# A change to a kernel

A Trainium2 kernel in Tile for eight cores. Each change is traced through the code before it is run; then its result is given, and at the end why.

## The inputs

From the reference program:

~~~python
kernel_name = 'mk_xattn_ffn_d1_seqx_r4_4917d7'
~~~

The reference program's inputs, by name, type and shape, before any split over the cores:

~~~text
x: bfloat16 [16, 256, 256]
ctx_768: bfloat16 [16, 256, 192]
L0_xattn_w_q: bfloat16 [256, 1024]
L0_xattn_w_k: bfloat16 [192, 1024]
L0_xattn_w_v: bfloat16 [192, 1024]
L0_xattn_w_o: bfloat16 [1024, 256]
L0_xattn_b_o: bfloat16 [256]
L0_ffn_router_w: bfloat16 [256, 8]
L0_ffn_router_b: bfloat16 [8]
L0_ffn_w1: bfloat16 [8, 256, 1024]
L0_ffn_b1: bfloat16 [8, 1024]
L0_ffn_w2: bfloat16 [8, 1024, 256]
L0_ffn_b2: bfloat16 [8, 256]
~~~

## The kernel

This version passes the check below.

~~~python
import concourse.bass as bass
from concourse import mybir
from concourse.alu_op_type import AluOpType as A
from concourse.bass import IndirectOffsetOnAxis
AF = mybir.ActivationFunctionType
AX = mybir.AxisListType
BF = mybir.dt.bfloat16
F32 = mybir.dt.float32
U32 = mybir.dt.uint32
CORES = ("core_a", "core_b", "hbm")
NT = 4
NSL = 5
ROW = 136
EPS = 1e-5
BIG = 65536.0
EXT = 272
CR = 1.5 * 2.0 ** 30
def input_shard_spec():
    return {
        "x": (CORES, None, None),
        "ctx_768": (CORES, None, None),
        "L0_ffn_w1": (CORES, None, None),
        "L0_ffn_b1": (CORES, None),
        "L0_ffn_w2": (CORES, None, None),
        "L0_ffn_b2": (CORES, None),
    }
def kernel(tc, ins, outs):
    nc = tc.nc
    out = outs[0]
    V, S, P, T = nc.vector, nc.scalar, nc.gpsimd, nc.tensor
    with (
        tc.sbuf_pool(name="const", bufs=1) as cp,
        tc.sbuf_pool(name="work", bufs=2) as wp,
        tc.sbuf_pool(name="prob", bufs=4) as pp,
        tc.psum_pool(name="ps_s", bufs=2) as ps_s,
        tc.psum_pool(name="ps_o", bufs=1) as ps_o,
        tc.psum_pool(name="ps_m", bufs=2) as ps_m,
        tc.tile_pool(name="dram", bufs=1, space=bass.MemoryType.DRAM) as dp,
    ):
        pid = V.partition_id()
        def load(eng, name, shape, src, dt=BF):
            t = cp.tile(shape, dt, name=name)
            eng.dma_start(out=t[:], in_=src)
            return t
        x_src = ins["x"].rearrange("b (t p) d -> p b t d", p=128)
        c_src = ins["ctx_768"].rearrange("b (t p) d -> p b t d", p=128)
        wk_src = ins["L0_xattn_w_k"].rearrange("(k p) n -> p k n", p=96)
        wv_src = ins["L0_xattn_w_v"].rearrange("(k p) n -> p k n", p=96)
        wq_src = ins["L0_xattn_w_q"].rearrange("(k p) n -> p k n", p=128)
        xt = [cp.tile([128, 2, 256], BF, name=f"xt{b}") for b in range(2)]
        ctx = [cp.tile([128, 2, 192], BF, name=f"ctx{b}") for b in range(2)]
        wk, wv, wq = [], [], []
        nc.sync.dma_start(out=xt[0][:], in_=x_src[:, 0])
        nc.scalar.dma_start(out=ctx[0][:], in_=c_src[:, 0])
        sl = [slice(h * 512, (h + 1) * 512) for h in range(2)]
        wk.append(load(nc.sync, "wk0", [96, 2, 512], wk_src[:, :, sl[0]]))
        wv.append(load(nc.scalar, "wv0", [96, 2, 512], wv_src[:, :, sl[0]]))
        wq.append(load(nc.sync, "wq0", [128, 2, 512], wq_src[:, :, sl[0]]))
        nc.sync.dma_start(out=xt[1][:], in_=x_src[:, 1])
        wv.append(load(nc.sync, "wv1", [96, 2, 512], wv_src[:, :, sl[1]]))
        nc.sync.dma_start(out=ctx[1][:], in_=c_src[:, 1])
        wk.append(load(nc.sync, "wk1", [96, 2, 512], wk_src[:, :, sl[1]]))
        wq.append(load(nc.sync, "wq1", [128, 2, 512], wq_src[:, :, sl[1]]))
        S.preload_act_table_set("natural_log_exp_and_others")
        epst = cp.tile([128, 1], F32, name="epst")
        V.memset(epst[:], EPS)
        mhalf = cp.tile([128, 1], F32, name="mhalf")
        P.memset(mhalf[:], -0.5)
        onesb = cp.tile([128, 128], BF, name="onesb")
        V.memset(onesb[:], 1.0)
        ident = cp.tile([128, 128], BF, name="ident")
        P.affine_select(out=ident[:], in_=onesb[:], pattern=[[-1, 128]], compare_op=A.is_equal,
                        fill=0.0, base=0, channel_multiplier=1)
        bo = load(nc.sync, "bo", [128, 256], ins["L0_xattn_b_o"][None, :].broadcast_to([128, 256]))
        rw = cp.tile([128, 2, 9], BF, name="rw")
        P.memset(rw[:, :, 8:9], 1.0)
        nc.sync.dma_start(out=rw[:, :, 0:8], in_=ins["L0_ffn_router_w"].rearrange("(k p) n -> p k n", p=128))
        boc = load(nc.sync, "boc", [128, 2], ins["L0_xattn_b_o"].rearrange("(k p) -> p k", p=128))
        rb = load(nc.sync, "rb", [128, 8], ins["L0_ffn_router_b"][None, :].broadcast_to([128, 8]))
        wo = cp.tile([128, 8, EXT], BF, name="wo")
        nc.sync.dma_start(out=wo[:, :, 0:256], in_=ins["L0_xattn_w_o"].rearrange("(k p) n -> p k n", p=128))
        bocb = cp.tile([128, 2, 128], BF, name="bocb")
        P.tensor_copy(bocb[:], boc[:, :, None].broadcast_to([128, 2, 128]))
        b1 = load(nc.sync, "b1", [128, 8], ins["L0_ffn_b1"].rearrange("o (m p) -> p (o m)", p=128))
        b2 = load(nc.sync, "b2", [1, 256], ins["L0_ffn_b2"][:, :])
        w1 = load(nc.sync, "w1", [128, 2, 1024], ins["L0_ffn_w1"].rearrange("o (k p) n -> p (o k) n", p=128))
        w2 = load(nc.sync, "w2", [128, 8, 256], ins["L0_ffn_w2"].rearrange("o (k p) n -> p (o k) n", p=128))
        def konst(name, shape, dt, pattern, base, cm):
            t = cp.tile(shape, dt, name=name)
            P.iota(t[:], pattern=pattern, base=base, channel_multiplier=cm, allow_small_or_imprecise_dtypes=True)
            return t
        mones = cp.tile([128, 128], BF, name="mones")
        P.memset(mones[:], -1.0)
        ntri = cp.tile([128, 128], BF, name="ntri")
        P.affine_select(out=ntri[:], in_=mones[:], pattern=[[-1, 128]], compare_op=A.is_gt,
                        fill=0.0, base=0, channel_multiplier=1)
        P.affine_select(out=ntri[:], in_=ntri[:], pattern=[[-1, 128]], compare_op=A.not_equal,
                        fill=-BIG, base=0, channel_multiplier=1)
        iota1 = konst("iota1", [128, 128, 8], BF, [[1, 128], [0, 8]], 1, 0)
        iotac = konst("iotac", [128, NSL], F32, [[128, NSL]], int(CR), 0)
        kinds = cp.tile([128, 32, 2], F32, name="kinds")
        for b in range(2):
            P.iota(kinds[:].rearrange("p (r b j) k -> p r b j k", b=2, j=2)[:, :, b, :, 0], pattern=[[256, 8], [128, 2]],
                   base=b * 2048 - 8192, channel_multiplier=0, allow_small_or_imprecise_dtypes=True)
        P.iota(kinds[:, :, 1], pattern=[[0, 32]], base=0, channel_multiplier=1, allow_small_or_imprecise_dtypes=True)
        ones32 = cp.tile([128, 32], F32, name="ones32")
        P.memset(ones32[:], 1.0)
        xs = cp.tile([128, NSL, ROW], F32, name="xs")
        P.memset(xs[:], 0.0)
        Yb = dp.tile([4096, 256], BF, name="Yb")
        b1f = cp.tile([128, 8], F32, name="b1f")
        P.tensor_copy(b1f[:], b1[:])
        xb = cp.tile([128, NT, EXT], F32, name="xb")
        def late():
            P.memset(xb[:, :, 264:EXT], 0.0)
            for b in range(2):
                P.tensor_tensor(xb[:, 2 * b:2 * b + 2, 0:256], xt[b][:], bo[:, None, :].broadcast_to([128, 2, 256]), A.add)
        def late_zero():
            zero = cp.tile([128, 2048], BF, name="zero")
            P.memset(zero[:], 0.0)
            for i in range(4):
                nc.gpsimd.dma_start(out=Yb[i * 1024:(i + 1) * 1024, :].rearrange("(p f) d -> p (f d)", p=128), in_=zero[:])
        rs1 = []
        def ln_stats(src, js, nm):
            n = len(js)
            st = cp.tile([128, n, 6], F32, name="st" + nm)
            mv = cp.tile([128, n, 2], F32, name="mv" + nm)
            for i, j in enumerate(js):
                V.bn_stats(st[:, i, :], src[:, j, 0:256])
            for i, j in enumerate(js):
                V.bn_aggr(mv[:, i, :], st[:, i, :])
            rs = cp.tile([128, n], F32, name="rs" + nm)
            if nm in ("x0", "r1"):
                lv = cp.tile([128, n], F32, name="lv" + nm)
                S.activation(lv[:], mv[:, :, 1], AF.Ln, bias=epst[:])
                S.activation(rs[:], lv[:], AF.Exp, scale=-0.5)
            else:
                P.tensor_tensor(rs[:], mv[:, :, 1], epst[:].broadcast_to([128, n]), A.add)
                last = P.tensor_tensor(rs[:], rs[:], mhalf[:].broadcast_to([128, n]), A.pow)
                if nm == "x1":
                    rs1.append(last.ins)
            return mv, rs
        cT = [cp.tile([96, 2, 256], BF, name=f"cT{b}") for b in range(2)]
        xT = [cp.tile([128, 2, 256], BF, name=f"xT{b}") for b in range(2)]
        def ctx_T(b):
            pc = ps_m.tile([128, 2, 256], BF, name="pc", tag="m")
            for k in range(2):
                for j in range(2):
                    T.transpose(pc[0:96, k, j * 128:(j + 1) * 128], ctx[b][:, j, k * 96:(k + 1) * 96], ident[:])
            (S.copy if b == 0 else V.tensor_copy)(cT[b][:], pc[0:96])
        def norm_x(b, st):
            mv, rs = st
            xh = cp.tile([128, 2, 256], BF, name=f"xh{b}")
            for j in range(2):
                V.tensor_scalar(xh[:, j, :], xt[b][:, j, :], mv[:, j, 0:1], rs[:, j:j + 1], A.subtract, A.mult)
            return xh
        def x_T(b, xh):
            pc = ps_m.tile([128, 2, 256], BF, name="pc", tag="m")
            for k in range(2):
                for j in range(2):
                    T.transpose(pc[:, k, j * 128:(j + 1) * 128], xh[:, j, k * 128:(k + 1) * 128], ident[:])
            V.tensor_copy(xT[b][:], pc[:])
        vv = cp.tile([128, NT, 1024], BF, name="vv")
        aT = cp.tile([128, 8, 512], BF, name="aT")
        ls = cp.tile([128, 16, 256], F32, name="ls")
        def warm(n):
            ps = ps_s.tile([128, 2, 2, 256], F32, name="ps", tag="s")
            for _ in range(n):
                T.matmul(ps[:, 0, 0, 0:128], onesb[:], onesb[:], start=True, stop=True)
        def proj0(w, inT, nm):
            pk = ps_s.tile([128, 2, 2, 256], F32, name="p0" + nm, tag="s")
            ts = []
            for hp in range(2):
                for k in range(2):
                    T.matmul(pk[:, hp, 0, :], w[0][:, k, hp * 128:(hp + 1) * 128], inT[:, k, :], start=(k == 0), stop=(k == 1))
            for hp in range(2):
                t = cp.tile([128, 256], BF, name=f"{nm}{hp}")
                (V.tensor_copy if nm == "q0" and hp == 0 else S.copy)(t[:], pk[:, hp, 0, :])
                ts.append(t[:])
            return ts
        def proj_qk(b, hp):
            h, c = hp // 4, slice((hp % 4) * 128, (hp % 4 + 1) * 128)
            pk = ps_m.tile([128, 2, 256], F32, name="pk", tag="m")
            for k in range(2):
                T.matmul(pk[:, 0, :], wk[h][:, k, c], cT[b][:, k, :], start=(k == 0), stop=(k == 1))
            for k in range(2):
                T.matmul(pk[:, 1, :], wq[h][:, k, c], xT[b][:, k, :], start=(k == 0), stop=(k == 1))
            kq = pp.tile([128, 2, 256], BF, name="kq")
            V.tensor_copy(kq[:], pk[:])
            return kq[:, 0, :], kq[:, 1, :]
        def proj_v(j, h):
            pv = ps_o.tile([128, 512], F32, name="pv", tag="o0")
            t = slice((j % 2) * 128, (j % 2 + 1) * 128)
            for k in range(2):
                T.matmul(pv[:], cT[j // 2][:, k, t], wv[h][:, k, :], start=(k == 0), stop=(k == 1))
            return lambda eng: eng(vv[:, j, h * 512:(h + 1) * 512], pv[:])
        def scores(kq):
            ps = ps_s.tile([128, 2, 2, 256], F32, name="ps", tag="s")
            for kt in range(2):
                for h in range(2):
                    r = slice(h * 64, (h + 1) * 64)
                    T.matmul(ps[:, h, kt, :], kq[0][r, kt * 128:(kt + 1) * 128], kq[1][r, :], start=True, stop=True)
            pT = pp.tile([128, 2, 2, 256], BF, name="pT")
            S.activation(pT[:].rearrange("p a b c -> p (a b c)"), ps[:].rearrange("p a b c -> p (a b c)"), AF.Exp, scale=0.125)
            return pT
        def attnv(s, pTs):
            b, hp0 = divmod(2 * s, 8)
            su = ps_o.tile([128, 2, 256], F32, name="su", tag="o0")
            av = ps_o.tile([128, 2, 256], F32, name="av", tag="o1")
            for i in range(2):
                for kt in range(2):
                    for h in range(2):
                        T.matmul(su[h * 64:(h + 1) * 64, i, :], onesb[:, 0:64], pTs[i][:, h, kt, :],
                                 start=(kt == 0), stop=(kt == 1))
            for i in range(2):
                for kt in range(2):
                    for h in range(2):
                        c = (2 * (hp0 + i) + h) * 64
                        T.matmul(av[h * 64:(h + 1) * 64, i, :], vv[:, 2 * b + kt, c:c + 64], pTs[i][:, h, kt, :],
                                 start=(kt == 0), stop=(kt == 1))
            l = ls[:, 2 * s:2 * s + 2, :]
            S.activation(l, su[:], AF.Ln)
            rc = wp.tile([128, 2, 256], F32, name="rc")
            S.activation(rc[:], l, AF.Exp, scale=-1.0)
            return lambda: V.tensor_tensor(aT[:, hp0:hp0 + 2, b * 256:(b + 1) * 256], av[:], rc[:], A.mult)
        x2 = cp.tile([128, NT, EXT], F32, name="x2")
        hx = cp.tile([128, NT, ROW], F32, name="hx")
        csn = cp.tile([128, 8], F32, name="csn")
        woT = cp.tile([128, 2, 1024], BF, name="woT")
        def wo_T(k):
            pc = ps_m.tile([128, 1024], BF, name="pc", tag="m")
            for hp in range(8):
                T.transpose(pc[:, hp * 128:(hp + 1) * 128], wo[:, hp, k * 128:(k + 1) * 128], ident[:])
            V.tensor_copy(woT[:, k, :], pc[:])
        def xraw_T(b):
            pc = ps_m.tile([128, 2, 256], BF, name="pc", tag="m")
            for k in range(2):
                for j in range(2):
                    T.transpose(pc[:, k, j * 128:(j + 1) * 128], xt[b][:, j, k * 128:(k + 1) * 128], ident[:])
            xr = cp.tile([128, 2, 256], BF, name=f"xr{b}")
            S.copy(xr[:], pc[:])
            return xr
        def router_weights(xrs):
            pb = ps_m.tile([128, 13, 9], F32, name="pb", tag="m")
            for hp in range(8):
                for k in range(2):
                    T.matmul(pb[:, hp, :], woT[:, k, hp * 128:(hp + 1) * 128], rw[:, k, :], start=(k == 0), stop=(k == 1))
            for k in range(2):
                T.matmul(pb[:, 8, :], onesb[:], rw[:, k, :], start=(k == 0), stop=(k == 1))
            for j in range(NT):
                for k in range(2):
                    T.matmul(pb[:, 9 + j, :], xrs[j // 2][:, k, (j % 2) * 128:(j % 2 + 1) * 128], rw[:, k, :], start=(k == 0), stop=False)
                for k in range(2):
                    T.matmul(pb[:, 9 + j, :], bocb[:, k, :], rw[:, k, :], start=False, stop=(k == 1))
            G = cp.tile([128, 13, 9], F32, name="G")
            V.tensor_copy(G[:], pb[:])
            P.tensor_scalar(csn[:], G[:, 8, 0:8], -1.0 / 256, None, A.mult)
            w8 = cp.tile([128, 13, 8], F32, name="w8")
            P.tensor_tensor(w8[:], G[:, :, 8:9].broadcast_to([128, 13, 8]), csn[:, None, :].broadcast_to([128, 13, 8]), A.mult)
            P.tensor_tensor(w8[:], w8[:], G[:, :, 0:8], A.add)
            P.tensor_copy(wo[:, :, 256:264], w8[:, 0:8, :])
            P.tensor_tensor(wo[:, :, 264:272], w8[:, 0:8, :], wo[:, :, 256:264], A.subtract)
            P.tensor_copy(xb[:, :, 256:264], w8[:, 9:13, :])
        def w_o(j, hps=range(8), pw=None):
            if pw is None:
                pw = ps_m.tile([128, EXT], F32, name="pw", tag="m")
            for hp in hps:
                T.matmul(pw[:], aT[:, hp, j * 128:(j + 1) * 128], wo[:, hp, :], start=(hp == 0), stop=(hp == 7))
            if hps[-1] == 7:
                V.tensor_tensor(x2[:, j, :], pw[:], xb[:, j, :], A.add)
            return pw
        sel = cp.tile([128, 8, NT], BF, name="sel")
        lgs = {}
        def select(b):
            js = (2 * b, 2 * b + 1)
            mv, rs = ln_stats(x2, js, f"r{b}")
            lg = cp.tile([128, 2, 8], F32, name=f"lg{b}")
            mx = cp.tile([128, 2, 8], F32, name=f"mx{b}")
            V.tensor_tensor(lg[:], x2[:, 2 * b:2 * b + 2, 256:264], x2[:, 2 * b:2 * b + 2, 264:272], A.add)
            for i in range(2):
                V.scalar_tensor_tensor(lg[:, i, :], lg[:, i, :], rs[:, i:i + 1], rb[:], A.mult, A.add)
            for i in range(2):
                V.max(mx[:, i, :], lg[:, i, :])
            V.tensor_tensor(sel[:, :, 2 * b:2 * b + 2].rearrange("p e j -> p j e"), lg[:], mx[:, :, 1:2].broadcast_to([128, 2, 8]), A.is_ge)
            lgs[b] = mv, rs, lg, mx
        def gates(b):
            mv, rs, lg, mx = lgs[b]
            dl = cp.tile([128, 2, 8], F32, name=f"dl{b}")
            V.tensor_tensor(dl[:], lg[:], mx[:, :, 0:1].broadcast_to([128, 2, 8]), A.subtract)
            ex = cp.tile([128, 2, 8], F32, name=f"ex{b}")
            last_exp = S.activation(ex[:], dl[:], AF.Exp)
            for i in range(2):
                (V if b else P).tensor_scalar(hx[:, 2 * b + i, 0:128].bitcast(BF), x2[:, 2 * b + i, 0:256], mv[:, i, 0:1], rs[:, i:i + 1], A.subtract, A.mult)
            sm = cp.tile([128, 2], F32, name=f"sm{b}")
            V.reduce_sum(sm[:], ex[:], axis=AX.X)
            rc4 = cp.tile([128, 2], F32, name=f"rc4{b}")
            V.reciprocal(rc4[:], sm[:])
            for i in range(2):
                V.tensor_scalar(hx[:, 2 * b + i, 128:136], ex[:, i, :], rc4[:, i:i + 1], None, A.mult)
            return last_exp
        X = dp.tile([4096, ROW], F32, name="X")
        M = cp.tile([128, 8, NT], BF, name="M")
        Yr = [cp.tile([128, 8, 2, 256], BF, name=f"Yr{b}") for b in range(2)]
        fin = [cp.tile([128, 2, 256], BF, name=f"fin{b}") for b in range(2)]
        every = [cp.tile([128, 8, 2, 256], BF, name=f"every{b}") for b in range(2)]
        shared = [t[:] for t in (M, X, *Yr, *every)]
        with tc.collective(replica_groups=[list(range(8))], shared_outs=shared, sems=8) as cc:
            def dispatch(b):
                n = cc.remote_dma_broadcast_einops(X[b * 2048:(b + 1) * 2048, :], hx[:, 2 * b:2 * b + 2, :], remote_sem=cc.sems[2 + b],
                                                   repeat="R p j f -> S (R j p) f")
                cc.wait_inc(cc.sems[2 + b], n, acquire=[X[:]])
            vjobs = [(1, 0), (0, 1), (1, 1), (2, 0), (3, 0), (2, 1), (3, 1), ()]
            ET = mybir.EngineType
            with tc.manual_schedule(engines={ET.PE, ET.Activation, ET.DVE}):
                warm(20)
                xh = norm_x(0, ln_stats(xt[0], range(2), "x0"))
                ctx_T(0)
                warm(6)
                x_T(0, xh)
                k0 = proj0(wk, cT[0], "k0")
                kqs = list(zip(k0, proj0(wq, xT[0], "q0")))
                proj_v(0, 0)(V.tensor_copy)
                pTs, xrs, pws, mult = {}, [], None, {}
                for s in range(8):
                    pTs[s] = [scores(kq) for kq in kqs]
                    if s > 1:
                        mult[s - 2]()
                    if vjobs[s]:
                        proj_v(*vjobs[s])(V.tensor_copy)
                    if s < 7:
                        b, hp = divmod(2 * s + 2, 8)
                        kqs = [proj_qk(b, hp), proj_qk(b, hp + 1)]
                    if s > 0:
                        mult[s - 1] = attnv(s - 1, pTs[s - 1])
                    if s == 0:
                        st = ln_stats(xt[1], range(2), "x1")
                    if s == 1:
                        ctx_T(1)
                        xh = norm_x(1, st)
                    if s == 2:
                        x_T(1, xh)
                    if s == 3:
                        with tc.issue_after(rs1[0]):
                            late()
                            late_zero()
                    if s in (3, 4):
                        wo_T(s - 3)
                        xrs.append(xraw_T(s - 3))
                    if s == 5:
                        router_weights(xrs)
                    if s == 6:
                        w_o(0)
                        w_o(1)
                    if s == 7:
                        select(0)
                        pws = [w_o(j, range(4)) for j in (2, 3)]
                        mult[6]()
                mult[7] = attnv(7, pTs[7])
                for j in (2, 3):
                    w_o(j, range(4, 6), pws[j - 2])
                mult[7]()
                for j in (2, 3):
                    w_o(j, range(6, 8), pws[j - 2])
                gates(0)
                select(1)
                n = cc.remote_dma_broadcast_einops(M[:], sel[:], remote_sem=cc.sems[0], rearrange="R p S j -> S p R j")
                cc.wait_inc(cc.sems[0], n, acquire=[M[:]])
                dispatch(0)
                last_exp = gates(1)
                dispatch(1)
            with tc.issue_after(last_exp.ins):
                S.preload_act_table(AF.Gelu)
            pp1 = ps_o.tile([128, 2, 32], F32, name="pp1", tag="o0")
            T.matmul(pp1[:, 1, :], onesb[:], M[:], start=True, stop=True)
            T.matmul(pp1[:, 0, :], ntri[:], M[:], start=True, stop=True)
            sc = cp.tile([128, 32], F32, name="sc")
            V.tensor_tensor_scan(sc[:], ones32[:], pp1[:, 1], 0.0, A.mult, A.add)
            w = cp.tile([128, 32], F32, name="w")
            V.tensor_tensor(w[:], sc[:], pp1[:, 0], A.add)
            t = cp.tile([128, 32], F32, name="t")
            V.tensor_scalar(t[:], w[:], BIG - 64.5, CR, A.add, A.add)
            t2 = cp.tile([128, 32], F32, name="t2")
            V.tensor_scalar(t2[:], t[:], CR, BIG, A.subtract, A.subtract)
            bb = cp.tile([128, 32], BF, name="bb")
            V.tensor_tensor(bb[:], w[:], t2[:], A.subtract)
            oha = cp.tile([128, 32, NSL], F32, name="oha")
            V.tensor_tensor(oha[:], t[:, :, None].broadcast_to([128, 32, NSL]), iotac[:, None, :].broadcast_to([128, 32, NSL]), A.is_equal)
            rhs = cp.tile([128, 32, 2, NSL], BF, name="rhs")
            for k in range(2):
                P.tensor_tensor(rhs[:, :, k, :], oha[:], kinds[:, :, k:k + 1].broadcast_to([128, 32, NSL]), A.mult)
            pi = ps_o.tile([128, 2, NSL], F32, name="pi", tag="o1")
            for q in range(4):
                ohb = cp.tile([128, 128, 8], BF, name=f"ohb{q}")
                V.tensor_tensor(ohb[:], iota1[:], bb[:, None, 8 * q:8 * q + 8].broadcast_to([128, 128, 8]), A.is_equal)
                for g in range(8):
                    T.matmul(pi[:], ohb[:, :, g], rhs[:, 8 * q + g], start=(q + g == 0), stop=(q + g == 10))
            r5 = cp.tile([128, 2, NSL], F32, name="r5")
            V.tensor_copy(r5[:], pi[:])
            idx = cp.tile([128, NSL], U32, name="idx")
            V.scalar_tensor_tensor(idx[:], r5[:, 0, :], 8192.0, r5[:, 1, :], A.add, A.add)
            for a in range(NSL):
                P.indirect_dma_start(out=xs[:, a, :], out_offset=None, in_=X[:, :],
                                     in_offset=IndirectOffsetOnAxis(ap=idx[:, a:a + 1], axis=0),
                                     bounds_check=4095, oob_is_err=False)
            xsT = cp.tile([128, 2, 640], BF, name="xsT")
            gate = cp.tile([128, NSL, 1], F32, name="gate")
            for a in range(NSL):
                pc = ps_m.tile([128, 2, 128], BF, name="pcs", tag="m")
                for k in range(2):
                    T.transpose(pc[:, k, :], xs[:, a, k * 64:(k + 1) * 64].bitcast(BF), ident[:])
                V.tensor_copy(xsT[:, :, a * 128:(a + 1) * 128], pc[:])
                V.tensor_copy(gate[:, a, :], xs[:, a, bass.ds(pid + 128, 1)])
            hT = cp.tile([128, 8, 640], BF, name="hT")
            ys = cp.tile([128, NSL, 256], BF, name="ys")
            for lo_, hi_ in ((0, 256), (256, 640)):
                for m in range(8):
                    ph = ps_s.tile([128, 512], F32, name="ph", tag="s")
                    for k in range(2):
                        T.matmul(ph[:, 0:hi_ - lo_], w1[:, k, m * 128:(m + 1) * 128], xsT[:, k, lo_:hi_], start=(k == 0), stop=(k == 1))
                    S.activation(hT[:, m, lo_:hi_], ph[:, 0:hi_ - lo_], AF.Gelu, bias=b1f[:, m:m + 1])
                for a in range(lo_ // 128, hi_ // 128):
                    py = ps_o.tile([128, 256], F32, name="py", tag=f"o{a % 2}")
                    T.matmul(py[:], onesb[0:1, :], b2[:], start=True, stop=False)
                    for m in range(8):
                        T.matmul(py[:], hT[:, m, a * 128:(a + 1) * 128], w2[:, m, :], start=False, stop=(m == 7))
                    V.tensor_scalar(ys[:, a, :], py[:], gate[:, a, :], None, A.mult)
                    st = P.indirect_dma_start(out=Yb[:, :], out_offset=IndirectOffsetOnAxis(ap=idx[:, a:a + 1], axis=0),
                                              in_=ys[:, a, :], in_offset=None, bounds_check=4095, oob_is_err=False)
                    if a > 0:
                        tc.declare_no_dep(st.ins, group="scatter", reason="the scatters write different rows")
                    tc.add_to_no_dep_group("scatter", st.ins)
            ns = [cc.remote_dma_broadcast_einops(Yr[b][:], Yb[b * 2048:(b + 1) * 2048, :], remote_sem=cc.sems[4 + b],
                                                 rearrange="R (S j p) f -> S p R j f", sizes={"j": 2, "p": 128}) for b in range(2)]
            for b in range(2):
                cc.wait_inc(cc.sems[4 + b], ns[b], acquire=[Yr[b][:]])
                pf = ps_m.tile([128, 512], F32, name="pf", tag="m")
                for r in range(8):
                    T.matmul(pf[:], ident[:], Yr[b][:, r].rearrange("p a b -> p (a b)"), start=(r == 0), stop=(r == 7))
                V.tensor_tensor(fin[b][:], pf[:].rearrange("p (a b) -> p a b", a=2), x2[:, 2 * b:2 * b + 2, 0:256], A.add)
                n = cc.remote_dma_broadcast_einops(every[b][:], fin[b][:], remote_sem=cc.sems[6 + b], repeat="R p j f -> S p R j f")
                cc.wait_inc(cc.sems[6 + b], n, acquire=[every[b][:]])
                for j in range(2):
                    (nc.sync if j == 0 else nc.scalar).dma_start(
                        out=out[:, :, :].rearrange("(r b) (j p) f -> b j p r f", b=2, p=128)[b, j], in_=every[b][:, :, j, :])
~~~

## The check

Each version is built for the chip and then run in the instruction-level simulator with its race detector on. The run must end, and the outputs must be finite and agree with the reference within bounds. A version can fail by a data race, a semaphore race, a deadlock, NaN or inf, wrong values, a read of memory that it has not written, or a refusal by the build. The simulator fills memory that was never written with NaN and refuses most reads of bytes that still belong to an earlier tile. Tile gives a tile its slot at its first write; tiles of one tag take their slots in the order in which the code first writes them, while other ready work may be reordered; a deadlock over slots is found when the kernel is built. The race detector takes semaphore waits and drains, with what follows from them, as order. Queue order serves between TensorE's matmuls and transposes, except in the row-tile case below; on another engine it does not order a compute instruction's write after an earlier compute instruction's read, whatever the distance. It also counts as data races, when nothing orders them, two engines on one PSUM bank and 32-partition quadrant, reads included; two matmuls from different row tiles of one tiling mode into one bank and quadrant; and two Pool instructions in which different Q7 cores both read or both write the same 16 partitions, the cores being counted from each operand's start partition. A wait on an engine's compute instruction covers its earlier compute instructions. Most reads of SBUF or PSUM bytes last written under another tensor's name are refused, padding included.

## Change 1, to the kernel above

~~~diff
--- before.py
+++ after.py
@@ -13,6 +13,7 @@
 ROW = 136
 EPS = 1e-5
 BIG = 65536.0
+LIMIT = 1e15
 EXT = 272
 CR = 1.5 * 2.0 ** 30
 def input_shard_spec():
@@ -32,6 +33,7 @@
         tc.sbuf_pool(name="const", bufs=1) as cp,
         tc.sbuf_pool(name="work", bufs=2) as wp,
         tc.sbuf_pool(name="prob", bufs=4) as pp,
+        tc.sbuf_pool(name="safe", bufs=1) as sp,
         tc.psum_pool(name="ps_s", bufs=2) as ps_s,
         tc.psum_pool(name="ps_o", bufs=1) as ps_o,
         tc.psum_pool(name="ps_m", bufs=2) as ps_m,
@@ -178,14 +180,14 @@
                 (V.tensor_copy if nm == "q0" and hp == 0 else S.copy)(t[:], pk[:, hp, 0, :])
                 ts.append(t[:])
             return ts
-        def proj_qk(b, hp):
+        def proj_qk(b, hp, pool=pp):
             h, c = hp // 4, slice((hp % 4) * 128, (hp % 4 + 1) * 128)
             pk = ps_m.tile([128, 2, 256], F32, name="pk", tag="m")
             for k in range(2):
                 T.matmul(pk[:, 0, :], wk[h][:, k, c], cT[b][:, k, :], start=(k == 0), stop=(k == 1))
             for k in range(2):
                 T.matmul(pk[:, 1, :], wq[h][:, k, c], xT[b][:, k, :], start=(k == 0), stop=(k == 1))
-            kq = pp.tile([128, 2, 256], BF, name="kq")
+            kq = pool.tile([128, 2, 256], BF, name="kq")
             V.tensor_copy(kq[:], pk[:])
             return kq[:, 0, :], kq[:, 1, :]
         def proj_v(j, h):
@@ -194,14 +196,16 @@
             for k in range(2):
                 T.matmul(pv[:], cT[j // 2][:, k, t], wv[h][:, k, :], start=(k == 0), stop=(k == 1))
             return lambda eng: eng(vv[:, j, h * 512:(h + 1) * 512], pv[:])
-        def scores(kq):
+        acc = cp.tile([128, 2, 12], F32, name="acc")
+        def scores(i, kq):
             ps = ps_s.tile([128, 2, 2, 256], F32, name="ps", tag="s")
             for kt in range(2):
                 for h in range(2):
                     r = slice(h * 64, (h + 1) * 64)
                     T.matmul(ps[:, h, kt, :], kq[0][r, kt * 128:(kt + 1) * 128], kq[1][r, :], start=True, stop=True)
             pT = pp.tile([128, 2, 2, 256], BF, name="pT")
-            S.activation(pT[:].rearrange("p a b c -> p (a b c)"), ps[:].rearrange("p a b c -> p (a b c)"), AF.Exp, scale=0.125)
+            S.activation(pT[:].rearrange("p a b c -> p (a b c)"), ps[:].rearrange("p a b c -> p (a b c)"), AF.Exp, scale=0.125,
+                         accum_out=acc[:, i // 8, i % 8:i % 8 + 1])
             return pT
         def attnv(s, pTs):
             b, hp0 = divmod(2 * s, 8)
@@ -221,8 +225,47 @@
             l = ls[:, 2 * s:2 * s + 2, :]
             S.activation(l, su[:], AF.Ln)
             rc = wp.tile([128, 2, 256], F32, name="rc")
-            S.activation(rc[:], l, AF.Exp, scale=-1.0)
+            S.activation(rc[:], l, AF.Exp, scale=-1.0, accum_out=acc[:, b, 8 + s % 4:9 + s % 4])
             return lambda: V.tensor_tensor(aT[:, hp0:hp0 + 2, b * 256:(b + 1) * 256], av[:], rc[:], A.mult)
+        def unsafe(b):
+            ok = cp.tile([128, 12], BF, name=f"ok{b}")
+            V.tensor_scalar(ok[:], acc[:, b, :], LIMIT, None, A.is_lt)
+            pk = ps_m.tile([128, 12], F32, name="pk", tag="m")
+            T.matmul(pk[0:1, :], onesb[:, 0:1], ok[:], start=True, stop=True)
+            cnt = cp.tile([1, 1], mybir.dt.int32, name=f"cnt{b}")
+            cf = cp.tile([1, 1], F32, name=f"cf{b}")
+            V.reduce_sum(cf[:], pk[0:1, :], axis=AX.X)
+            V.tensor_copy(cnt[:], cf[:])
+            return nc.values_load(cnt[0:1, 0:1], min_val=0, max_val=128 * 12) != 128 * 12
+        def safe_attention(b):
+            for hp in range(8):
+                kq = proj_qk(b, hp, sp)
+                for h in range(2):
+                    r = slice(h * 64, (h + 1) * 64)
+                    ps = ps_m.tile([128, 2, 256], F32, name="pss", tag="m")
+                    for qt in range(2):
+                        T.matmul(ps[:, qt, :], kq[1][r, qt * 128:(qt + 1) * 128], kq[0][r, :], start=True, stop=True)
+                    nm = sp.tile([128, 2], F32, name="nm")
+                    V.reduce_max(nm[:], ps[:], axis=AX.X)
+                    V.tensor_scalar(nm[:], nm[:], -0.125, None, A.mult)
+                    p = sp.tile([128, 2, 256], BF, name="psafe")
+                    sm = sp.tile([128, 2], F32, name="smsafe")
+                    for qt in range(2):
+                        S.activation(p[:, qt, :], ps[:, qt, :], AF.Exp, scale=0.125, bias=nm[:, qt:qt + 1], accum_out=sm[:, qt:qt + 1])
+                    V.reciprocal(sm[:], sm[:])
+                    for qt in range(2):
+                        V.tensor_scalar(p[:, qt, :], p[:, qt, :], sm[:, qt:qt + 1], None, A.mult)
+                    pt = ps_m.tile([128, 2, 256], BF, name="ptsafe", tag="m")
+                    for kt in range(2):
+                        for qt in range(2):
+                            T.transpose(pt[:, kt, qt * 128:(qt + 1) * 128], p[:, qt, kt * 128:(kt + 1) * 128], ident[:])
+                    pts = sp.tile([128, 2, 256], BF, name="ptss")
+                    V.tensor_copy(pts[:], pt[:])
+                    av = ps_m.tile([128, 256], F32, name="avsafe", tag="m")
+                    for kt in range(2):
+                        c = (2 * hp + h) * 64
+                        T.matmul(av[r, :], vv[:, 2 * b + kt, c:c + 64], pts[:, kt, :], start=(kt == 0), stop=(kt == 1))
+                    V.tensor_copy(aT[r, hp, b * 256:(b + 1) * 256], av[r, :])
         x2 = cp.tile([128, NT, EXT], F32, name="x2")
         hx = cp.tile([128, NT, ROW], F32, name="hx")
         csn = cp.tile([128, 8], F32, name="csn")
@@ -322,7 +365,7 @@
                 proj_v(0, 0)(V.tensor_copy)
                 pTs, xrs, pws, mult = {}, [], None, {}
                 for s in range(8):
-                    pTs[s] = [scores(kq) for kq in kqs]
+                    pTs[s] = [scores(2 * s + i, kq) for i, kq in enumerate(kqs)]
                     if s > 1:
                         mult[s - 2]()
                     if vjobs[s]:
@@ -349,6 +392,8 @@
                     if s == 5:
                         router_weights(xrs)
                     if s == 6:
+                        with tc.If(unsafe(0), preferred_fallthrough_block=False):
+                            safe_attention(0)
                         w_o(0)
                         w_o(1)
                     if s == 7:
@@ -363,6 +408,11 @@
                     w_o(j, range(6, 8), pws[j - 2])
                 gates(0)
                 select(1)
+                with tc.If(unsafe(1), preferred_fallthrough_block=False):
+                    safe_attention(1)
+                    for j in (2, 3):
+                        w_o(j)
+                    select(1)
                 n = cc.remote_dma_broadcast_einops(M[:], sel[:], remote_sem=cc.sems[0], rearrange="R p S j -> S p R j")
                 cc.wait_inc(cc.sems[0], n, acquire=[M[:]])
                 dispatch(0)
~~~

### Trace

1. Hunks in order.
   - `LIMIT = 1e15`: a constant.
   - Pool `sp`, SBUF, bufs=1.
   - `proj_qk(..., pool=pp)`: the pool of `kq` becomes a parameter.
   - `acc` [128,2,12] fp32 in `cp`; `scores(i, kq)` writes `acc[:, i // 8, i % 8]` through `accum_out`.
   - `attnv` writes `acc[:, b, 8 + s % 4]` through `accum_out`.
   - `unsafe(b)`: `ok`, `cnt`, `cf` in `cp`, one PSUM tile of tag "m", a register load.
   - `safe_attention(b)`: tiles in `sp`, PSUM tag "m", writes `aT`.
   - The call of `scores` passes `2 * s + i`.
   - At s == 6: `tc.If(unsafe(0))` around `safe_attention(0)`.
   - After `select(1)`: `tc.If(unsafe(1))` around `safe_attention(1)`, two `w_o` and a second `select(1)`.

2. Space. `sp` holds `kq`, `psafe`, `ptss` at 1024 bytes each and two tiny tiles, about 3.2 KiB. The large tiles (`ls`, `Yr`, `every` 16 KiB each; `hT` 10 KiB; `vv`, `aT`, the four `ohb` and `pT` 8 KiB each; the weights and the rest) come to roughly 172 KiB before small tiles, against about 208 KiB. The space closes. No new PSUM tag appears; every new PSUM tile fits one bank of "m".

3. Is every column of `acc` written before it is read? For i = 0..7, `scores` fills row 0, columns 0..7 (s = 0..3); i = 8..15 fills row 1. `attnv(0..3)` has b = 0 and columns 8..11; `attnv(4..7)` has b = 1. `attnv(3)` is called in trip s = 4, so row 0 is complete at s = 6. `attnv(7)` is called before `unsafe(1)`, so row 1 is complete there. Closed.

4. Which way does the condition go? `ok` is 1.0 where a sum is below 1e15. The matmul with `onesb[:, 0:1]` contracts 128 partitions, giving 128 per column; `reduce_sum` over 12 gives 1536, exact in fp32 and equal to `128 * 12`. With ordinary scores the sum over 1024 exponentials is far below 1e15, and the sum of reciprocals is too. The count is then 1536, `!=` is false, and neither body runs. Only scaled scores in the high twenties or more would enter it; the drawn inputs are not printed, but the passing version takes exponentials without any maximum and stays right.

5. Operand rules. `ok` is written by VectorE from SBUF fp32. `pk[0:1, :]` in PSUM is read by VectorE, which may read PSUM; `cnt` is int32 in SBUF. The accumulator outputs are fp32 [128,1] in SBUF, as ScalarE allows. In `safe_attention`, scores have q on partitions and k on columns, maximum and sum run along k, and the transpose returns k to partitions for `vv`. Nothing illegal shows. The printed lines do not include the internals of `values_load` or `tc.If` under `manual_schedule`; they cannot be judged here.

6. Do the "m" slots (two) deadlock? At s == 6 both `proj_qk` tiles are copied out by `V.tensor_copy(kq[:], pk[:])` before `unsafe(0)`. In the body, `pk` is evacuated to `kq`, `pss` ends with the two activations, `ptsafe` with the copy to `pts`, `avsafe` with the copy to `aT`; each next tile waits on something already issued ahead of it. At the second If, `pws` has been held since s == 7, but `w_o(j, range(6, 8), ...)` ends with the add into `x2` before `unsafe(1)`. No cycle.

7. PSUM row tiles. For h = 0 and h = 1 the score matmuls use rows 0:64 and 64:128. They write different `pss` tiles, and the later tile that takes a bank waits for its previous reader. No conflict appears.

8. First If, false path: who later reads something written only inside it? The body writes `aT`, an existing tile already filled for b = 0 by `mult[0]`..`mult[3]` (the last at s = 5). The `sp` and "m" tiles of the body are read only in the body. Skipping it leaves `w_o(0)` with the earlier `aT`. Closed.

9. Second If, false path. `safe_attention(1)` again writes `aT`; `w_o(j)` rewrites `x2[:, j, :]`, filled before; `select(1)` rewrites `sel[:, :, 2:4]`, filled before. Those tiles are created outside. But `select` also creates tiles: `lg = cp.tile(..., name=f"lg{b}")`, `mx`, and through `ln_stats` `st`, `mv`, `lv`, `rs`. Does the second call create new ones? Yes: each call runs `cp.tile` afresh. With bufs=1 and tag equal to the name, the second `lg1` takes the slot of the first after its last access.

10. Which handles does `gates(1)` use? The call ends with `lgs[b] = mv, rs, lg, mx`. This is Python and runs while the kernel is traced, whatever the register holds at run time. So after the If, `lgs[1]` names the second set. `gates(1)` then reads `lg[:]`, `mx[:, :, 0:1]`, `mv[:, i, 0:1]` and `rs[:, i:i + 1]` of that set.

11. Who writes the second set? Only `V.bn_aggr`, `S.activation(rs...)`, `V.tensor_tensor(lg...)`, `V.scalar_tensor_tensor` and `V.max` inside the If. By step 4 these are skipped. `V.tensor_tensor(dl[:], lg[:], ...)` therefore reads a tile no executed instruction wrote.

12. Would the reused slot rescue it? With one slot per tag, the bytes hold the first `select(1)`'s values, numerically the right ones. Yet those bytes were last written under the earlier tile, and the check refuses this VectorE read of SBUF bytes last written under another tensor's name. The values are not wrong and not NaN; the read itself is refused. Could both calls share one tensor? Nothing in `select` caches a tile, so they are two. `gates(0)` is untouched, since `lgs[0]` comes from the unconditional `select(0)`.

13. Semaphores. The broadcast of `sel` and both dispatches stay outside the Ifs, with their waits; no collective increment becomes conditional.

14. Weighing. The ordinary data path, slots and counts close. The one fault is certain whenever the second body is skipped, independent of schedule: `gates(1)` reads `lg1`, `mx1`, mean and `rs` tiles written only inside the skipped branch. A refusal by the builder over a tile crossing the If is possible but not shown by the lines. The forecast is a refused read of stale bytes.

Verdict before the run: it reads memory that it has not written, or goes out of bounds (chance of passing: 15 in 100).

### Result

The version read memory that it had not written, or went out of bounds.

~~~text
concourse.bass_interp.WorkerFailure: Worker process crashed during simulation: 1 (exit code 1), 2 (exit code 1), 3 (exit code 1), 4 (exit code 1), 5 (exit code 1), 6 (exit code 1), 7 (exit code 1), 8 (exit code 1)
Worker 1 raised RuntimeError: Attempt to read data for sbuf tensor lg1_1861 (id: 284) accessed memory that's potentially conflicting with
- lg1_1360 (line 320, id: 203)
(The other workers' errors are in this exception's `raised`, and on stderr.)
~~~

## Trying a fix

Steps 9 to 12 found it: lg1_1860-series naming aside, lg1_1861 (id 284) is the skipped second select(1)'s tile, and lg1_1360 (id 203, line 320) the first call's. The repair here makes both calls share lg1, mx1 and the tiles of ln_stats.

~~~diff
--- before.py
+++ after.py
@@ -124,15 +124,20 @@
                 nc.gpsimd.dma_start(out=Yb[i * 1024:(i + 1) * 1024, :].rearrange("(p f) d -> p (f d)", p=128), in_=zero[:])
         rs1 = []
+        kept = {}
+        def keep(shape, name):
+            if name not in kept:
+                kept[name] = cp.tile(shape, F32, name=name)
+            return kept[name]
         def ln_stats(src, js, nm):
             n = len(js)
-            st = cp.tile([128, n, 6], F32, name="st" + nm)
-            mv = cp.tile([128, n, 2], F32, name="mv" + nm)
+            st = keep([128, n, 6], "st" + nm)
+            mv = keep([128, n, 2], "mv" + nm)
             for i, j in enumerate(js):
                 V.bn_stats(st[:, i, :], src[:, j, 0:256])
             for i, j in enumerate(js):
                 V.bn_aggr(mv[:, i, :], st[:, i, :])
-            rs = cp.tile([128, n], F32, name="rs" + nm)
+            rs = keep([128, n], "rs" + nm)
             if nm in ("x0", "r1"):
-                lv = cp.tile([128, n], F32, name="lv" + nm)
+                lv = keep([128, n], "lv" + nm)
                 S.activation(lv[:], mv[:, :, 1], AF.Ln, bias=epst[:])
                 S.activation(rs[:], lv[:], AF.Exp, scale=-0.5)
@@ -318,6 +323,6 @@
             js = (2 * b, 2 * b + 1)
             mv, rs = ln_stats(x2, js, f"r{b}")
-            lg = cp.tile([128, 2, 8], F32, name=f"lg{b}")
-            mx = cp.tile([128, 2, 8], F32, name=f"mx{b}")
+            lg = keep([128, 2, 8], f"lg{b}")
+            mx = keep([128, 2, 8], f"mx{b}")
             V.tensor_tensor(lg[:], x2[:, 2 * b:2 * b + 2, 256:264], x2[:, 2 * b:2 * b + 2, 264:272], A.add)
             for i in range(2):
~~~

The first select(1) always writes the shared tiles, so gates(1) reads written bytes under the same name on either path. The space total does not grow, since each tag already had one slot. The conditional rewrites add dependencies on earlier reads, which Tile tracks. The remaining risk is a fault after gates(1), such as a race around the second If and the sends, that the refusal hid. Chance of passing: 82 in 100.

The patched version passed the check.

The patched version passed, so both calls of `select(1)` are now built on shared tiles; it was not run on a chip. The patch removes the refused read and gives up no part of the change. On the skipped path it leaves the same values in the same bytes, since each tag had one slot already. For a chip it therefore likely changes nothing there, and mainly makes the reuse explicit so that the check accepts it. `st` and `lv` did not have to be shared: only `ln_stats` reads them, after it has written them. It orders the conditional rewrites after earlier uses of the same tiles. No name of a "lg1_1860-series" is printed; the tensors are `lg1_1861` and `lg1_1360`. The run does not show either guarded body executing.

## Why change 1 failed

The deciding rule is the check's: most reads of SBUF or PSUM bytes last written under another tensor's name are refused, this VectorE read among them, even where the values are right. In the passing kernel `select(1)` ran once, unconditionally, so the tiles that `gates(1)` reads were always the ones just written.

On a chip the shared bytes would hold the first call's right values, so likely only the checker objects (not run).

The trace in hindsight. The forecast was right, and by the right cause. Steps 10 to 12 decided it, and they hold.

One sentence of step 4 is false: "Only scaled scores in the high twenties or more would enter it." Columns 8 to 11 of `acc` hold sums of reciprocals, so a query whose scaled scores for one head are all strongly negative, about -40.1 or below, would enter it too. The forecast does not turn on that sentence; it needs only that the second body is skipped.

Step 5 left the internals of `values_load` and `tc.If` open. The first result shows that the build accepted them and that the simulation reached this read, and the patched version then ran to its end. Step 2's total is rough, but the build found space.

To carry over. When a helper that creates tiles and rebinds a Python handle is called again inside a runtime If, check which tile later code outside the If reads and whether the skipped path wrote it.
